# A change to a kernel

A Trainium2 kernel in raw Bass. Each change is traced through the code before it is run; then its result is given, and at the end why.

## The inputs

The reference program's inputs, by name, type and shape:

~~~text
x: float32 [3125, 256]
src: int32 [50000]
dst: int32 [50000]
edge_type_16: int32 [50000]
edge_weight1: float32 [50000, 1]
L0_gnn_w1: float32 [16, 128, 2, 2]
L0_gnn_loop_w1: float32 [256, 256]
L0_gnn_b1: float32 [256]
L0_gnn_w2: float32 [16, 128, 2, 2]
L0_gnn_loop_w2: float32 [256, 256]
L0_gnn_b2: float32 [256]
L0_ffn_Wr: float32 [256, 8]
L0_ffn_br: float32 [8]
L0_ffn_W1: float32 [8, 256, 256]
L0_ffn_b1: float32 [8, 256]
L0_ffn_g1: float32 [8, 256]
L0_ffn_be1: float32 [8, 256]
L0_ffn_m1: float32 [8, 256]
L0_ffn_v1: float32 [8, 256]
L0_ffn_W2: float32 [8, 256, 256]
L0_ffn_b2: float32 [8, 256]
L0_ffn_g2: float32 [8, 256]
L0_ffn_be2: float32 [8, 256]
L0_ffn_m2: float32 [8, 256]
L0_ffn_v2: float32 [8, 256]
L0_ffn_Wo: float32 [8, 256, 256]
L0_ffn_bo: float32 [8, 256]
L1_gnn_W1: float32 [256, 256]
L1_gnn_b1: float32 [256]
L1_gnn_W2: float32 [256, 256]
L1_gnn_att_src: float32 [256]
L1_gnn_att_dst: float32 [256]
L1_gnn_b2: float32 [256]
L1_ffn_Wr: float32 [256, 8]
L1_ffn_br: float32 [8]
L1_ffn_W1: float32 [8, 256, 512]
L1_ffn_b1: float32 [8, 512]
L1_ffn_W2: float32 [8, 512, 256]
L1_ffn_b2: float32 [8, 256]
L1_ffn_gamma: float32 [256]
L1_ffn_beta: float32 [256]
L2_gnn_W_self: float32 [256, 256]
L2_gnn_W_neigh: float32 [256, 256]
L2_ffn_Wg: float32 [256, 8]
L2_ffn_bg: float32 [8]
L2_ffn_W1: float32 [8, 256, 1024]
L2_ffn_b1: float32 [8, 1024]
L2_ffn_W2: float32 [8, 1024, 256]
L2_ffn_b2: float32 [8, 256]
L3_gnn_W1: float32 [256, 256]
L3_gnn_a1_src: float32 [4, 64]
L3_gnn_a1_dst: float32 [4, 64]
L3_gnn_b1: float32 [256]
L3_gnn_ln_g: float32 [256]
L3_gnn_ln_b: float32 [256]
L3_gnn_W2: float32 [256, 256]
L3_gnn_a2_src: float32 [1, 256]
L3_gnn_a2_dst: float32 [1, 256]
L3_gnn_b2: float32 [256]
L3_ffn_attention_mask: float32 [8, 1, 1, 256]
L3_ffn_wr: float32 [256, 1]
L3_ffn_br: float32 [1]
L3_ffn_w1: float32 [256, 1024]
L3_ffn_b1: float32 [1024]
L3_ffn_w2: float32 [1024, 256]
L3_ffn_b2: float32 [256]
~~~

## The kernel

This version passes the check below. Parts that the changes do not touch are left out, as marked.

~~~python
from contextlib import ExitStack
import numpy as np
import concourse.bass as bass
from concourse import mybir
ALU = mybir.AluOpType
ACT = mybir.ActivationFunctionType
AX = mybir.AxisListType.X
F32 = mybir.dt.float32
BF16 = mybir.dt.bfloat16
I32 = mybir.dt.int32
U32 = mybir.dt.uint32
P = 128
D = 256
DC = D // P
N = 3125
NPT = 125
NT = N // NPT
# ... lines 18 to 26 left out
UN = 5
# ... lines 28 to 30 left out
TB = 256
# ... lines 32 to 36 left out
        self.eng, self.sem, self.n = eng, sem, 0
# ... lines 38 to 41 left out
def hold(eng, sem, count):
    eng.wait_ge(sem, count)
    eng.sem_inc(Net.passed[eng.engine], 1)
def start(eng, *sems):
    for sem in sems:
        eng.sem_inc(sem, 1)
def ahead(eng, sem, count):
    hold(eng, sem, count + 1)
class LoopChain:
    def __init__(self, eng, sem, i, per):
        self.eng, self.sem, self.i, self.per, self.n = eng, sem, i, per, 0
    def __call__(self, ins):
        ins.then_inc(self.sem, 1)
        self.n += 1
        hold(self.eng, self.sem, self.i * self.per + self.n)
    def all(self, steps):
        for ins in steps:
            ins.then_inc(self.sem, 1)
        self.n += len(steps)
        hold(self.eng, self.sem, self.i * self.per + self.n)
    def end(self):
        assert self.n == self.per, f"this loop's body makes {self.n} steps, not {self.per}"
# ... lines 64 to 77 left out
    def sem(self, name):
        self.sems.append(self.ctx.enter_context(self.nc.semaphore(f"{self.tag}_{name}")))
        return self.sems[-1]
# ... lines 81 to 93 left out
def setup(K):
    nc = K.nc
    with Phase(nc, "setup") as ph:
# ... lines 97 to 106 left out
        def _(dve):
# ... lines 108 to 114 left out
            dve.tensor_scalar(K.ident[:, :], K.row_f[:, :], K.col_f[:, 0:1], None, ALU.is_equal).then_inc(consts, 1)
# ... lines 116 to 124 left out
def sort_edges(K, rec, addr):
    nc = K.nc
    with Phase(nc, "sort") as ph:
# ... lines 128 to 170 left out
        def _(dve):
# ... lines 172 to 197 left out
            with dve.Fori(0, NT) as b:
                turn = LoopChain(dve, lstep, b, 5)
# ... lines 200 to 204 left out
                turn.end()
# ... lines 206 to 214 left out
            with dve.Fori(0, NT) as b:
                turn = LoopChain(dve, lstep2, b, 2)
# ... lines 217 to 219 left out
                turn.end()
# ... lines 221 to 239 left out
def edge_rows(K):
    nc = K.nc
    CB = KT // 4
    with Phase(nc, "edge_rows") as ph:
# ... lines 244 to 270 left out
        def _(pe):
            pe.wait_ge(taken, 4)
            pe.wait_ge(step, 4)
            for i, rows in enumerate((src_p, K.slot_dst)):
                for c in range(4):
                    pe.transpose(K.ps[0:CB, i * 4 + c, 0:P], rows[:, c * CB:(c + 1) * CB], K.ident[:, :]).then_inc(turned, 1)
# ... lines 277 to 287 left out
def relation_tables(K, tag, w_name, loop_name, pre, pre_steps, norm, scatter=None):
    nc = K.nc
    U = 14
    with Phase(nc, tag) as ph:
        loaded, prep, dchain = ph.sem("loaded"), ph.sem("prep"), ph.sem("dchain")
        s_pre, s_tr, s_xt, s_mm = ph.sem("pre"), ph.sem("tr"), ph.sem("xt"), ph.sem("mm")
# ... lines 294 to 300 left out
        xin, xt = ph.sb("xin", [P, UN, D]), ph.sb("xt", [P, UN, DC, P])
        stage = ph.sb("stage", [P, UN, R, DC, P])
        stats, mv = ph.sb("stats", [P, UN, 6]), ph.sb("mv", [P, UN, 2])
        s_var, s_rstd, s_free = ph.sem("var"), ph.sem("rstd"), ph.sem("free")
        if scatter is not None:
# ... lines 306 to 310 left out
        ps_t = [K.ps[:, 0, 0:D], K.ps[:, 1, 0:D]]
        banks = [2, 3, 4, 5]
        @block.sync
        def _(sp):
# ... lines 315 to 331 left out
            if scatter is not None:
# ... lines 333 to 335 left out
        def _(dve):
# ... lines 337 to 353 left out
            with dve.Fori(0, NT // UN) as it:
                turn = LoopChain(dve, dchain, it, pre_steps)
                if norm:
                    row_stats(turn, dve, stats, mv, [K.x[:, it * UN + u, :] for u in range(UN)])
                    dve.tensor_scalar(mv[:, :, 1], mv[:, :, 1], LN_EPS, None, ALU.add).then_inc(s_var, 1)
                    hold(dve, s_rstd, it + 1)
                    turn(dve.reciprocal(mv[:, :, 1], mv[:, :, 1]))
                for u in range(UN):
                    pre(dve, turn, it * UN + u, u, xin[:, u, :], mv, bias).then_inc(s_pre, 1)
                for u in range(UN):
                    t = it * UN + u
                    ahead(dve, s_free, it)
                    for q in (1, 3, 5, 7, 8):
                        ahead(dve, s_mm, t * NQ + q + 1)
# ... lines 368 to 374 left out
                turn.end()
        @block.scalar
        def _(act):
            start(act, s_xt, ev_act)
            with act.Fori(0, NT // UN) as it:
                if norm:
                    hold(act, s_var, it + 1)
                    act.sqrt(mv[:, :, 1], mv[:, :, 1]).then_inc(s_rstd, 1)
                for u in range(UN):
                    t = it * UN + u
                    hold(act, s_tr, t + 1)
                    if u == 0:
                        ahead(act, s_mm, it * (UN * NQ))
                    act.copy(xt[:, u, :, :], ps_t[u % 2].rearrange("p (c f) -> p c f", c=DC)).then_inc(s_xt, 1)
                    if u == 0:
                        ahead(act, s_free, it)
                    for q in (0, 2, 4, 6):
                        ahead(act, s_mm, t * NQ + q + 1)
# ... lines 393 to 395 left out
        if scatter is not None:
# ... lines 397 to 415 left out
        def _(pe):
            start(pe, s_mm)
            pe.wait_ge(prep, 7 + DC)
            pe.wait_ge(loaded, 64)
            with pe.Fori(0, NT // UN) as it:
                for u in range(UN):
                    t = it * UN + u
                    hold(pe, s_pre, t + 1)
                    ahead(pe, s_xt, t)
                    for c in range(DC):
                        mm = pe.transpose(ps_t[u % 2][:, c * P:(c + 1) * P], xin[:, u, c * P:(c + 1) * P], K.ident[:, :])
                    mm.then_inc(s_tr, 1)
                    ahead(pe, s_xt, t + 1)
                    for q in range(NQ - 1):
# ... lines 430 to 434 left out
                        pe.matmul(K.ps[:, banks[q % 4], :], xt[:, u, c, :],
                                  diag[:, c, rg * 4:rg * 4 + 4, :].rearrange("p r f -> p (r f)"),
                                  start=True, stop=True).then_inc(s_mm, 1)
                    for c in range(DC):
                        mm = pe.matmul(K.ps[:, 6, 0:D], xt[:, u, c, :], w_loop[:, c, :], start=c == 0, stop=c == DC - 1)
                    mm.then_inc(s_mm, 1)
def edge_sum(K, tag, table, rows, weights, count=False, heads=0):
# ... lines 442 to 445 left out
    W = heads * (D // heads + 1) if heads else D
    TCOLS = TW if heads else D
    with Phase(nc, tag) as ph:
        zeroed, s_idx, s_hot, s_mm, s_acc = (ph.sem(n) for n in ("zeroed", "idx", "hot", "mm", "acc"))
# ... lines 450 to 459 left out
        def _(act):
            with act.Fori(0, NG // RING) as it:
                for b in range(RING):
                    g = it * RING + b
                    hold(act, s_mm, (g + 1) * G)
                    act.copy(ring_idx[:, b, :], rows[:, bass.ds(g * G, G)]).then_inc(s_idx, 1)
        @block.gpsimd
        def _(pool):
            if count:
                pool.memset(one_b[:, :], 1.0).then_inc(s_one, 1)
            with pool.Fori(0, NG // RING) as it:
                for b in range(RING):
                    g = it * RING + b
                    hold(pool, s_idx, g + 1)
                    hold(pool, s_mm, (g + 1) * G)
# ... lines 475 to 478 left out
        def one_hot(dve, it, b):
            g = it * RING + b
            hold(dve, s_mm, (g + 1) * G)
            if heads > 1:
                hold(dve, gathered[b], (it + 1) * (16 * G))
            for u in range(G):
                k = g * G + u
                dst = K.slot_dst[:, bass.ds(k, 1)]
                if weights is None or heads > 1:
                    ins = dve.tensor_scalar(hot[:, b, u, :], K.row_f[:, :], dst, None, ALU.is_equal)
                else:
                    w = weights[:, bass.ds(k, 1), 0] if heads else weights[:, bass.ds(k, 1)]
                    ins = dve.tensor_scalar(hot[:, b, u, :], K.row_f[:, :], dst, w, ALU.is_equal, ALU.mult)
                ins.then_inc(s_hot, 1)
                if heads > 1:
                    wide = weights[:, bass.ds(k, 1), :].rearrange("p a h -> p (a h)").unsqueeze(2).to_broadcast([P, heads, W // heads])
                    dve.tensor_tensor(heads_of(msg[:, b, u, :], heads), heads_of(rows_in[:, b, u, :], heads), wide,
                                      ALU.mult).then_inc(s_hot, 1)
                if count:
                    dve.tensor_scalar(hot_b[:, b, u, :], K.row_b[:, :], dst, None, ALU.is_equal).then_inc(s_hot, 1)
        def add(dve, it, b):
            g = it * RING + b
            for q in range(GP):
                n = g * GP + q
                bank = (b * GP + q) % BANKS
                tile = nc.values_load(K.tile_of[0:1, bass.ds(g * G + q * PAIR, 1)], engines=[dve.engine], min_val=0,
                                      max_val=NT - 1, skip_runtime_bounds_check_because="it counts NT - 1 comparisons")
                hold(dve, s_mm, n * PAIR + PAIR + SLOTS)
                hold(dve, s_acc, n + BANKS)
                dve.tensor_tensor(K.acc[:, tile, 0:W], K.acc[:, tile, 0:W], K.ps[:, bank, 0:W], ALU.add).then_inc(s_acc, 1)
                if count:
                    hold(dve, s_deg, n + BANKS)
                    dve.tensor_tensor(K.degree[:, bass.ds(tile, 1)], K.degree[:, bass.ds(tile, 1)],
                                      K.ps[:, bank, D:D + 1], ALU.add).then_inc(s_deg, 1)
        @block.vector
        def _(dve):
            dve.sem_inc(s_acc, BANKS)
            dve.sem_inc(s_deg, BANKS)
            if not heads:
                dve.memset(K.acc[:, :, :], 0.0).then_inc(zeroed, 1)
                if count:
                    dve.memset(K.degree[:, :], 0.0).then_inc(zeroed, 1)
                dve.wait_ge(zeroed, 2 if count else 1)
            with dve.Fori(0, NG // RING) as it:
                ahead = 2 if heads > 1 else RING
                for b in range(RING + ahead):
                    if b < RING:
                        one_hot(dve, it, b)
                    if b >= ahead:
                        add(dve, it, b - ahead)
        @block.tensor
        def _(pe):
            pe.sem_inc(s_mm, SLOTS)
            if count:
                pe.wait_ge(s_one, 1)
            with pe.Fori(0, NG // RING) as it:
                for b in range(RING):
                    g = it * RING + b
                    hold(pe, gathered[b], (it + 1) * (16 * G))
                    hold(pe, s_hot, (g + 1) * (G * per))
                    for q in range(GP):
                        n = g * GP + q
                        bank = (b * GP + q) % BANKS
                        hold(pe, s_acc, n + 1)
                        if count:
                            hold(pe, s_deg, n + 1)
                        for i in range(PAIR):
                            u = q * PAIR + i
                            mm = pe.matmul(K.ps[:, bank, 0:W], hot[:, b, u, :], msg[:, b, u, 0:W],
                                           start=i == 0, stop=i == PAIR - 1)
                            if not count:
                                mm.then_inc(s_mm, 1)
                        for i in range(PAIR if count else 0):
                            u = q * PAIR + i
                            pe.matmul(K.ps[:, bank, D:D + 1], hot_b[:, b, u, :], one_b[:, :], start=i == 0,
                                      stop=i == PAIR - 1, skip_group_check=True).then_inc(s_mm, 1)
def node_pass(K, tag, w_names, vectors, pre, pre_steps, norm=None, post=None, post_steps=0, act_post=None,
              table=None, keep_xt=False, keep_xn=False, batch_post=None, batch_steps=0, gate_cols=0, gates_exp=True,
              ones_cols=None):
    nc = K.nc
# ... lines 559 to 565 stand in the diff
        w_sb = ph.sb("w", [P, DC, max(wide, 1)])
        vec = {n: ph.sb(f"vec_{n}", [P, c]) for n, c in vectors}
        xin, xt = ph.sb("xin", [P, UN, D]), ph.sb("xt", [P, UN, DC, P])
        stats, mv = ph.sb("stats", [P, UN, 6]), ph.sb("mv", [P, UN, 2])
        tools = Net()
        tools.vec, tools.mv, tools.ph, tools.xin = vec, mv, ph, xin
        tools.s_exp, tools.s_sum = s_exp, ph.sem("sum")
        tools.work = ph.sb("work", [P, UN, D])
        tools.work2 = ph.sb("work2", [P, UN, 64])
        tools.small = ph.sb("small", [P, UN, 4])
        block = ph.block()
        n_loads = (len(w_names) + len(vectors)) * 16
        ps_t = [K.ps[:, 0, 0:D], K.ps[:, 1, 0:D]]
        ps_y = [K.ps[:, 2 + u, :] for u in range(UN)]
        has_post, has_act, products = post is not None, act_post is not None, bool(w_names)
        @block.sync
        def _(sp):
            for n, name in enumerate(w_names):
                cols = wide // len(w_names)
                with nc.allow_non_contiguous_dma(reason="a weight vector by partitions"):
                    sp.dma_start(w_sb[:, :, n * cols:(n + 1) * cols],
                                 K.inp[name].rearrange("(c p) n -> p c n", p=P)).then_inc(loaded, 16)
            for name, c in vectors:
                v = K.inp[name]
                v = v.rearrange("h f -> (h f)") if len(v.shape) == 2 else v
                sp.dma_start(vec[name][:, :], v.partition_broadcast(P)).then_inc(loaded, 16)
            if table is not None:
                rows, ready = table
                if ones_cols is not None:
                    sp.wait_ge(s_ones, 1)
                with sp.Fori(0, NT // UN) as it:
                    if has_post:
                        ahead(sp, s_post, (it + 1) * UN)
                    if has_act:
                        ahead(sp, s_apost, (it + 1) * UN)
                    sp.dma_start(rows[bass.ds(it * (UN * P), UN * P), :].rearrange("(t p) f -> p t f", p=P),
                                 ready(it)).then_inc(s_stored, 16)
                sp.wait_ge(s_stored, NT // UN * 16)
        @block.vector
        def _(dve):
            start(dve, s_post)
            if ones_cols is not None:
# ... lines 608 to 625 stand in the diff
                        ahead(dve, s_mm, it * UN + u + 1)
                        post(dve, turn, it * UN + u, u, ps_y[u], tools).then_inc(s_post, 1)
                if batch_post is not None:
# ... lines 629 to 638 stand in the diff
                for u in range(UN):
                    t = it * UN + u
                    hold(act, s_tr, t + 1)
                    if u == 0:
                        if products:
                            ahead(act, s_mm, it * UN)
# ... lines 645 to 650 stand in the diff
                        act_post(act, it * UN + u, u, ps_y[u], tools).then_inc(s_apost, 1)
# ... lines 652 to 657 stand in the diff
                start(pool, s_kept)
                with pool.Fori(0, NT // UN) as it:
                    for u in range(UN):
                        t = it * UN + u
                        if keep_xn:
                            hold(pool, s_pre, t + 1)
                            pool.tensor_copy(K.aux[:, t, :], xin[:, u, :]).then_inc(s_kept, 1)
                        if keep_xt:
                            ahead(pool, s_xt, t + 1)
                            pool.tensor_copy(K.xt[:, :, bass.ds(t * P, P)], xt[:, u, :, :]).then_inc(s_kept, 1)
        @block.tensor
        def _(pe):
            start(pe, s_mm)
# ... lines 671 to 697 stand in the diff
    return pre
def softmax_gates(K, bias_name, cols):
    def batch(dve, turn, it, ps, tools):
        logits = tools.work2[:, :, 0:cols]
        top = tools.small[:, :, 0]
        b = tools.vec[bias_name][:, :].unsqueeze(1).to_broadcast([P, UN, cols])
        turn(dve.tensor_tensor(logits, ps, b, ALU.add))
        turn(dve.tensor_reduce(top, logits, AX, ALU.max))
        dve.tensor_tensor(logits, logits, top.unsqueeze(2).to_broadcast([P, UN, cols]), ALU.subtract).then_inc(tools.s_sum, 1)
        hold(dve, tools.s_exp, it + 1)
        turn(dve.tensor_reduce(top, logits, AX, ALU.add))
        turn(dve.reciprocal(top, top))
        return dve.tensor_tensor(K.gate[:, bass.ds(it * UN, UN), :], logits, top.unsqueeze(2).to_broadcast([P, UN, cols]), ALU.mult)
    return batch
def dense_experts(K, tag):
    nc = K.nc
    NE = 8
    CH = UN * P
    HF = CH // 2
    with Phase(nc, tag) as ph:
        consts, prep, turned = ph.sem("consts"), ph.sem("prep"), ph.sem("turned")
        w_in = [ph.sem("w_in0"), ph.sem("w_in1")]
        s_one, s_h1, s_two, s_h2, s_out, s_add = (ph.sem(n) for n in ("one", "h1", "two", "h2", "out", "add"))
        s_gt, s_gc, s_go, s_fin, s_root = (ph.sem(n) for n in ("gt", "gc", "go", "fin", "root"))
        w1, w2, wo = (ph.sb(n, [P, 2, DC, D]) for n in ("w1", "w2", "wo"))
        bo = ph.sb("bo", [NE, D])
        raw = ph.sb("raw", [P, P])
        raw2 = ph.sb("raw2", [32, P])
        cst = ph.sb("cst", [P, 10, NE, DC])
        h1 = ph.sb("h1", [P, 2, DC, HF])
        h2 = ph.sb("h2", [P, DC, CH])
        gate_t, gate_c, s_copied = ph.sb("gate_t", [NE, 2, P]), ph.sb("gate_c", [P, NE]), ph.sem("copied")
        block = ph.block()
        ES = NE * DC
        order = ["b1", "g1", "be1", "m1", "v1", "b2", "g2", "be2", "m2", "v2"]
        B = {n: cst[:, i, :, :] for i, n in enumerate(order)}
        ps_one = [[K.ps[:, 0, 0:HF], K.ps[:, 1, 0:HF]], [K.ps[:, 2, 0:HF], K.ps[:, 3, 0:HF]]]
        ps_two = [[K.ps[:, 4, 0:HF], K.ps[:, 5, 0:HF]], [K.ps[:, 6, 0:HF], K.ps[:, 7, 0:HF]]]
        ps_out = [K.ps[:, 2, 0:D], K.ps[:, 3, 0:D]]
        NCH = NT // UN
        @block.sync
        def _(sp):
            for i, n in enumerate(order):
                rows = K.inp[f"L0_ffn_{n}"].rearrange("e (c p) -> (e c) p", p=P)
                dst = raw[i * ES:(i + 1) * ES, :] if i < 8 else raw2[(i - 8) * ES:(i - 7) * ES, :]
                sp.dma_start(dst, rows).then_inc(consts, 16)
            sp.dma_start(bo[:, :], K.inp["L0_ffn_bo"]).then_inc(consts, 16)
            with sp.Fori(0, NE // 2) as eo:
                for b in range(2):
                    ahead(sp, s_out, eo * (2 * NT) if b == 0 else eo * (2 * NT))
                    for name, w in (("W1", w1), ("W2", w2), ("Wo", wo)):
                        sp.dma_start(w[:, b, :, :], K.inp[f"L0_ffn_{name}"][bass.ds(eo * 2 + b, 1), :, :].rearrange(
                            "a (c p) n -> p (a c) n", p=P)).then_inc(w_in[b], 16)
        @block.vector
        def _(dve):
            start(dve, s_add, s_gc, s_fin)
            link = Chain(dve, prep)
            dve.wait_ge(turned, 2)
            flat = cst[:, :, :, :].rearrange("p a e c -> p (a e c)")
            link(dve.tensor_copy(flat[:, 0:8 * ES], K.ps[:, 0, 0:P]))
            link(dve.tensor_copy(flat[:, 8 * ES:10 * ES], K.ps[:, 1, 0:2 * ES]))
            for g, b, be, m, v in (("g1", "b1", "be1", "m1", "v1"), ("g2", "b2", "be2", "m2", "v2")):
                link(dve.tensor_scalar(B[v], B[v], 1e-3, None, ALU.add))
            dve.wait_ge(s_root, 2)
            for g, b, be, m, v in (("g1", "b1", "be1", "m1", "v1"), ("g2", "b2", "be2", "m2", "v2")):
                link(dve.reciprocal(B[v], B[v]))
                link(dve.tensor_tensor(B[g], B[g], B[v], ALU.mult))
                link(dve.tensor_tensor(B[b], B[b], B[m], ALU.subtract))
                link(dve.tensor_tensor(B[b], B[b], B[g], ALU.mult))
                link(dve.tensor_tensor(B[be], B[be], B[b], ALU.add))
            with dve.Fori(0, NE) as e:
                with dve.Fori(0, NCH) as ch:
                    n = e * NT + ch * UN
                    for u in range(UN):
                        t = ch * UN + u
                        ahead(dve, s_out, n + u + 1)
                        dve.scalar_tensor_tensor(out=K.x[:, t, :], in0=ps_out[u % 2],
                                                 scalar=K.gate[:, t, bass.ds(e, 1)],
                                                 in1=K.x[:, t, :], op0=ALU.mult, op1=ALU.add).then_inc(s_add, 1)
            with dve.Fori(0, NT) as t:
# ... lines 778 to 806 left out
        def _(pe):
            start(pe, s_two, s_out, s_gt)
            pe.wait_ge(consts, 11 * 16)
            pe.transpose(K.ps[:, 0, 0:P], raw[:, :], K.ident[:, :]).then_inc(turned, 1)
            pe.transpose(K.ps[:, 1, 0:32], raw2[:, :], K.ident[0:32, 0:32]).then_inc(turned, 1)
            pe.wait_ge(prep, 2)
            with pe.Fori(0, NE // 2) as eo:
                for b in range(2):
                    hold(pe, w_in[b], (eo + 1) * 48)
                    with pe.Fori(0, NCH) as ch:
# ... lines 817 to 819 left out
                        for h in range(2):
                            if h == 1:
                                ahead(pe, s_add, m)
                            for oc in range(DC):
                                for c in range(DC):
                                    mm = pe.matmul(ps_one[h][oc], w1[:, b, c, oc * P:(oc + 1) * P],
                                                   K.xt[:, c, bass.ds(ch * CH + h * HF, HF)], start=c == 0, stop=c == DC - 1)
# ... lines 827 to 844 left out
            with pe.Fori(0, NT) as t:
                ahead(pe, s_gc, t)
                hold(pe, s_copied, t + 1)
                pe.transpose(K.ps[0:NE, 0, 0:P], gate_c[:, :], K.ident[:, :]).then_inc(s_gt, 1)
# ... lines 849 to 873 left out
def edge_weights(K, tag, heads, self_tiles):
# ... lines 875 to 878 left out
    NE = KT // GE
# ... lines 880 to 883 left out
    with Phase(nc, tag) as ph:
# ... lines 885 to 887 left out
        s_hot2, s_back, s_logit, s_exp, mchain = (ph.sem(n) for n in ("hot2", "back", "logit", "exp", "mchain"))
# ... lines 889 to 990 left out
        def _(dve):
# ... lines 992 to 999 left out
            with dve.Fori(0, NE // 2) as it:
                turn = LoopChain(dve, lchain, it, 2 * (1 + 2 * (GE // SB) + 2))
# ... lines 1002 to 1040 left out
                turn.end()
            dve.wait_ge(s_red, NE * BK + 2)
            with dve.Fori(0, NT // MU) as it:
                turn = LoopChain(dve, mchain, it, 3 * MU)
# ... lines 1045 to 1050 left out
                turn.end()
# ... lines 1052 to 1066 left out
            with dve.Fori(0, NE // 2) as it:
                turn = LoopChain(dve, lchain2, it, 4)
# ... lines 1069 to 1080 left out
                turn.end()
        @block.tensor
        def _(pe):
# ... lines 1084 to 1087 left out
            with pe.Fori(0, NE // 2) as it:
# ... lines 1089 to 1101 left out
                for b in range(2):
# ... lines 1103 to 1105 left out
                    for j in range(GE // QB):
                        for h in range(H):
# ... lines 1108 to 1110 left out
                            for i in range(QB):
# ... lines 1112 to 1114 left out
                                mm = pe.matmul(bank[:, i * P:(i + 1) * P], ring_e[:, b, u, h:h + 1].to_broadcast([P, P]),
                                               K.ident[:, :], start=False, stop=True)
# ... lines 1117 to 1128 left out
def finish_attention(K, tag, heads, bias_name, relu=False, to_aux=False):
# ... lines 1130 to 1196 left out
def wide_experts(K, tag, turns, pairs, HC, act, load, target):
# ... lines 1198 to 1201 left out
    with Phase(nc, tag) as ph:
# ... lines 1203 to 1251 left out
        def _(pe):
            start(pe, s_out)
            with pe.Fori(0, turns) as eo:
                for b in range(pairs):
                    hold(pe, w_in[b], (eo + 1) * 64)
                    with pe.Fori(0, NCH) as ch:
                        n = ((eo * pairs + b) * NCH + ch) * (HC * 2)
                        m = (eo * pairs + b) * NT + ch * UN
                        for hc in range(HC):
                            for half in range(2):
# ... lines 1262 to 1264 left out
                                for c in range(DC):
                                    mm = pe.matmul(ps_one[q % 4], w1[:, b, c, hc * P:(hc + 1) * P],
                                                   K.xt[:, c, bass.ds(ch * CH + half * HF, HF)], start=c == 0, stop=c == DC - 1)
# ... lines 1268 to 1275 left out
def route_tokens(K, tag):
    nc = K.nc
    NE = 8
    NS = NB_X * TB
    with Phase(nc, tag) as ph:
# ... lines 1281 to 1310 left out
        def _(dve):
# ... lines 1312 to 1328 left out
            wide = [P, NT, NE]
            link(dve.tensor_tensor(incl[:, :, :], incl[:, :, :], tot[:, :, :], ALU.subtract))
            link(dve.tensor_tensor(incl[:, :, :], incl[:, :, :], first[:, :].unsqueeze(1).to_broadcast(wide), ALU.add))
# ... lines 1332 to 1347 left out
            for i in range(2):
                link(dve.tensor_tensor(tmp[:, :, :], slot[:, :, :], s12[:, i, :].unsqueeze(2).to_broadcast(wide), ALU.is_equal))
# ... lines 1350 to 1378 left out
def sorted_experts(K, tag, load, act, HC):
    nc = K.nc
    QT = TB // P
    with Phase(nc, tag) as ph:
        w_in = [ph.sem(f"w_in{b}") for b in range(2)]
        s_tr, s_xt, s_one, s_h, s_out, s_y, s_free = (ph.sem(n) for n in ("tr", "xt", "one", "h", "out", "y", "free"))
# ... lines 1385 to 1387 left out
        xs, xt = ph.sb("xs", [P, 2, QT, D]), ph.sb("xt", [P, 2, DC, TB])
        h, y = ph.sb("h", [P, 2, HC, TB]), ph.sb("y", [P, 2, QT, D])
        block = ph.block()
        ps_t = K.ps[:, 0:DC, 0:TB]
# ... lines 1392 to 1408 left out
        def _(pe):
            pe.sem_inc(s_out, 2 * QT)
            with pe.Fori(0, NB_X // 2) as it:
                for b in range(2):
                    n = it * 2 + b
                    hold(pe, w_in[b], (it + 1) * 80)
                    hold(pe, s_xt, n + 1)
                    for q in range(QT):
                        for c in range(DC):
                            mm = pe.transpose(ps_t[:, c, q * P:(q + 1) * P], xs[:, b, q, c * P:(c + 1) * P], K.ident[:, :])
                    mm.then_inc(s_tr, 1)
                    hold(pe, s_xt, n + 2)
                    for hc in range(HC):
                        hold(pe, s_h, n * HC + hc + 1)
                        for c in range(DC):
                            mm = pe.matmul(ps_one[hc % 4], w1[:, b, c, hc * P:(hc + 1) * P], xt[:, b, c, :],
# ... lines 1425 to 1434 left out
        def _(sc):
            sc.sem_inc(s_xt, 1)
            sc.sem_inc(s_h, 4)
            with sc.Fori(0, NB_X // 2) as it:
                for b in range(2):
                    n = it * 2 + b
                    hold(sc, s_tr, n + 1)
                    hold(sc, s_out, (n + 1) * QT)
                    sc.copy(xt[:, b, :, :], ps_t).then_inc(s_xt, 1)
# ... lines 1444 to 1468 left out
def combine_experts(K, tag):
    nc = K.nc
    with Phase(nc, tag) as ph:
# ... lines 1472 to 1487 left out
        def _(dve):
            dve.sem_inc(s_add, 1)
            with dve.Fori(0, NT // UN) as it:
                turn = LoopChain(dve, lchain, it, 2)
# ... lines 1492 to 1497 left out
                turn.end()
def route_two(K, tag):
    nc = K.nc
    NE, CAP = 8, float(-(-N * 5 // (4 * 8)))
    with Phase(nc, tag) as ph:
# ... lines 1503 to 1526 left out
        def _(dve):
            link = Chain(dve, step)
            real = K.xt[:, :, :].rearrange("p c (t n) -> p c t n", n=P)[:, :, :, 0:NPT]
# ... lines 1530 to 1554 left out
def add_normed(K, tag, gamma_name, beta_name):
    nc = K.nc
    with Phase(nc, tag) as ph:
        loaded, chain, s_var, s_rstd = (ph.sem(n) for n in ("loaded", "chain", "var", "rstd"))
# ... lines 1559 to 1566 left out
        def _(sc):
            with sc.Fori(0, NT // UN) as it:
                hold(sc, s_var, it + 1)
                sc.sqrt(mv[:, :, 1], mv[:, :, 1]).then_inc(s_rstd, 1)
        @block.vector
        def _(dve):
            dve.wait_ge(loaded, 32)
            with dve.Fori(0, NT // UN) as it:
                turn = LoopChain(dve, chain, it, 2 * UN + 1 + 4)
                row_stats(turn, dve, stats, mv, [K.aux[:, it * UN + u, :] for u in range(UN)])
                dve.tensor_scalar(mv[:, :, 1], mv[:, :, 1], LN_EPS, None, ALU.add).then_inc(s_var, 1)
                hold(dve, s_rstd, it + 1)
                turn(dve.reciprocal(mv[:, :, 1], mv[:, :, 1]))
                rows = K.aux[:, bass.ds(it * UN, UN), :]
                wide = [P, UN, D]
                turn(dve.tensor_tensor(rows, rows, mv[:, :, 0].unsqueeze(2).to_broadcast(wide), ALU.subtract))
                turn(dve.tensor_tensor(rows, rows, mv[:, :, 1].unsqueeze(2).to_broadcast(wide), ALU.mult))
                turn(dve.tensor_tensor(rows, rows, gamma[:, :].unsqueeze(1).to_broadcast(wide), ALU.mult))
                x_rows = K.x[:, bass.ds(it * UN, UN), :]
                turn(dve.tensor_tensor(x_rows, x_rows, rows, ALU.add))
                turn.end()
            dve.tensor_tensor(K.x[:, :, :], K.x[:, :, :], beta[:, :].unsqueeze(1).to_broadcast([P, NT, D]), ALU.add)
def top_two_gates(K, bias_name, cols):
    def batch(dve, turn, it, ps, tools):
        logits, best, marked = (tools.work2[:, :, i * 8:i * 8 + 8] for i in range(3))
        top = tools.small[:, :, 0]
        wide = [P, UN, cols]
        b = tools.vec[bias_name][:, :].unsqueeze(1).to_broadcast(wide)
# ... lines 1595 to 1601 left out
        dve.tensor_tensor(logits, logits, top.unsqueeze(2).to_broadcast(wide), ALU.subtract).then_inc(tools.s_sum, 1)
        hold(dve, tools.s_exp, it + 1)
        turn(dve.scalar_tensor_tensor(out=logits, in0=marked, scalar=-BIG, in1=logits, op0=ALU.is_equal, op1=ALU.mult))
        turn(dve.tensor_reduce(top, logits, AX, ALU.add))
        turn(dve.reciprocal(top, top))
        return dve.tensor_tensor(K.gate[:, bass.ds(it * UN, UN), :], logits, top.unsqueeze(2).to_broadcast(wide), ALU.mult)
    return batch, 6 + 2 * UN
def largest_gates(K, tag, count):
    nc = K.nc
    with Phase(nc, tag) as ph:
# ... lines 1612 to 1629 left out
        def _(dve):
            link = Chain(dve, step)
            wide = [P, NT, NPT]
            eye = K.ident[:, 0:NPT].unsqueeze(1).to_broadcast(wide)
            dve.tensor_tensor(diag[:, :, :], eye, K.token_w[:, :].unsqueeze(2).to_broadcast(wide), ALU.mult).then_inc(s_diag, 1)
# ... lines 1635 to 1641 left out
            with dve.Fori(0, NT) as t:
                turn = LoopChain(dve, lchain, t, 3)
# ... lines 1644 to 1649 left out
                turn.end()
# ... lines 1651 to 1663 left out
def build(nc, inp, out, upto=99):
    K = Net()
    K.nc, K.inp = nc, inp
    ctx = ExitStack()
    with ctx:
# ... lines 1669 to 1673 left out
        K.ps = ctx.enter_context(nc.psum_tensor("ps", [P, 8, 512], F32))
        K.x = sb("x_nodes", [P, NT, D])
        K.acc = sb("acc", [P, NT, TW])
        K.loop_out = K.aux = sb("aux", [P, NT, D])
        K.row_f, K.row_b = sb("row_f", [P, P]), sb("row_b", [P, P], BF16)
        K.col_f = sb("col_f", [P, 1])
        K.ident, K.ident_b = sb("ident", [P, P]), sb("ident_b", [P, P], BF16)
        K.before, K.ones = sb("before", [P, P]), sb("ones", [P, P])
        K.tile_of, K.rel_row, K.src_row = (sb(n, [P, KT], I32) for n in ("tile_of", "rel_row", "src_row"))
        K.slot_dst, K.slot_w = sb("slot_dst", [P, KT]), sb("slot_w", [P, KT])
        K.degree = sb("degree", [P, NT])
        K.rec_dram = nc.dram_tensor("rec_dram", [KT * P + EC, 4], F32).ap()
        K.rel_table = nc.dram_tensor("rel_table", [NPAD, R, D], F32).ap()
        K.node_table = nc.dram_tensor("node_table", [NPAD, D], F32).ap()
        K.att_table = nc.dram_tensor("att_table", [NPAD, TW], F32).ap()
        K.dinv = sb("dinv", [P, NT])
        K.pair_rows = nc.dram_tensor("pair_rows", [2, KT, P], BF16).ap()
        rel_rows = K.rel_table.rearrange("n r f -> (n r) f")
        setup(K)
        def pre_norm(dve, turn, t, u, xin, mv, bias):
            return dve.tensor_scalar(xin, K.x[:, t, :], mv[:, u, 0:1], mv[:, u, 1:2], ALU.subtract, ALU.mult)
        def pre_hidden(dve, turn, t, u, xin, mv, bias):
            turn(dve.tensor_tensor(xin, K.acc[:, t, 0:D], bias[:, :], ALU.add))
            turn(dve.tensor_tensor(xin, xin, K.loop_out[:, t, :], ALU.add))
            return dve.tensor_scalar(xin, xin, 0.0, None, ALU.max)
# ... lines 1699 to 1703 left out
        K.src_tile, K.tile_f = sb("src_tile", [P, KT]), sb("tile_f", [P, KT])
        K.in_tile = sb("in_tile", [NT, KT], BF16)
# ... lines 1706 to 1710 left out
        if upto >= 1:
            K.xt = sb("xt_nodes", [P, DC, NPAD])
            K.gate = sb("gate", [P, NT, 8])
            node_pass(K, "prep0", ["L0_ffn_Wr"], [("L0_ffn_br", 8)], normed(K), 0, norm=lambda t: K.x[:, t, :],
                      keep_xt=True, batch_post=softmax_gates(K, "L0_ffn_br", 8), batch_steps=4, gate_cols=8)
            dense_experts(K, "experts0")
        if upto >= 2:
# ... lines 1718 to 1726 left out
            node_pass(K, "gcn", ["L1_gnn_W1"], [], normed(K), 0, norm=lambda t: K.x[:, t, :], post=scaled,
                      table=(K.node_table, aux_rows))
            edge_sum(K, "sum3", K.node_table, K.src_row, None)
            def gcn_out(dve, turn, t, u, xin, tools):
                turn(dve.tensor_tensor(xin, K.acc[:, t, 0:D], K.aux[:, t, :], ALU.add))
                turn(dve.scalar_tensor_tensor(out=xin, in0=xin, scalar=K.dinv[:, bass.ds(t, 1)],
                                              in1=tools.vec["L1_gnn_b1"][:, :], op0=ALU.mult, op1=ALU.add))
                return dve.tensor_scalar(xin, xin, 0.0, None, ALU.max)
            post, act_post, n = attention_rows(K, 1, "L1_gnn_att_src", "L1_gnn_att_dst")
            node_pass(K, "gat1", ["L1_gnn_W2"], [("L1_gnn_b1", D), ("L1_gnn_att_src", D), ("L1_gnn_att_dst", D)],
                      gcn_out, 2, post=post, post_steps=n, act_post=act_post, table=(K.att_table, acc_rows),
# ... lines 1738 to 1741 left out
        if upto >= 3:
            K.pick = sb("pick", [P, 2], I32)
            node_pass(K, "prep1", [], [], normed(K), 0, norm=lambda t: K.x[:, t, :], keep_xt=True, keep_xn=True)
# ... lines 1745 to 1755 left out
        if upto >= 4:
# ... lines 1757 to 1765 left out
            node_pass(K, "sage", ["L2_gnn_W_neigh", "L2_gnn_W_self"], [], normed(K), 0, norm=lambda t: K.x[:, t, :],
                      post=max_k, post_steps=2 + MAXK // 4, table=(K.node_table, aux_rows))
            edge_sum(K, "sum4", K.node_table, K.src_row, None)
            add_mean(K, "res2")
        if upto >= 5:
# ... lines 1771 to 1781 left out
            node_pass(K, "prep2", ["L2_ffn_Wg"], [("L2_ffn_bg", 8)], normed(K), 0, norm=lambda t: K.x[:, t, :],
                      keep_xn=True, batch_post=gates, batch_steps=n, gate_cols=8)
# ... lines 1784 to 1786 left out
        if upto >= 6:
            LOOPED = 1250 // NPT
            post, act_post, n = attention_rows(K, 4, "L3_gnn_a1_src", "L3_gnn_a1_dst")
            node_pass(K, "gat2", ["L3_gnn_W1"], [("L3_gnn_a1_src", D), ("L3_gnn_a1_dst", D)], normed(K), 0,
                      norm=lambda t: K.x[:, t, :], post=post, post_steps=n, act_post=act_post, table=(K.att_table, acc_rows),
# ... lines 1792 to 1795 left out
            def mid_norm(dve, turn, t, u, xin, tools):
                turn(dve.tensor_scalar(xin, K.aux[:, t, :], tools.mv[:, u, 0:1], tools.mv[:, u, 1:2], ALU.subtract, ALU.mult))
                turn(dve.tensor_tensor(xin, xin, tools.vec["L3_gnn_ln_g"][:, :], ALU.mult))
                turn(dve.tensor_tensor(xin, xin, tools.vec["L3_gnn_ln_b"][:, :], ALU.add))
                return dve.tensor_scalar(xin, xin, 0.0, None, ALU.max)
            post, act_post, n = attention_rows(K, 1, "L3_gnn_a2_src", "L3_gnn_a2_dst")
            node_pass(K, "gat3", ["L3_gnn_W2"], [(f"L3_gnn_{v}", D) for v in ("ln_g", "ln_b", "a2_src", "a2_dst")],
                      mid_norm, 3, norm=lambda t: K.aux[:, t, :], post=post, post_steps=n, act_post=act_post,
# ... lines 1804 to 1807 left out
        if upto >= 7:
# ... lines 1809 to 1817 left out
            node_pass(K, "prep3", ["L3_ffn_wr"], [("L3_ffn_br", 1)], normed(K), 0, norm=lambda t: K.x[:, t, :],
                      keep_xt=True, keep_xn=True, batch_post=token_weights, gate_cols=1, gates_exp=False)
# ... lines 1820 to 1839 left out
~~~

## The check

Each version is built for the chip and then run in the instruction-level simulator with its race detector on. The run must end, and the outputs must be finite and agree with the reference within bounds. A version can fail by a data race, a semaphore race, a deadlock, NaN or inf, wrong values, a read of memory that it has not written, or a refusal by the build. The simulator fills memory that was never written with NaN and refuses most reads of bytes that still belong to an earlier tile.

## Change 1, to the kernel above

~~~diff
--- before.py
+++ after.py
@@ -559,7 +559,7 @@
     wide = D * len(w_names) if w_names and not gate_cols else gate_cols
     with Phase(nc, tag) as ph:
         loaded, s_stored = ph.sem("loaded"), ph.sem("stored")
-        dchain, s_var, s_rstd = ph.sem("dchain"), ph.sem("var"), ph.sem("rstd")
+        dchain, bchain, s_var, s_rstd = ph.sem("dchain"), ph.sem("bchain"), ph.sem("var"), ph.sem("rstd")
         s_pre, s_tr, s_xt, s_mm = ph.sem("pre"), ph.sem("tr"), ph.sem("xt"), ph.sem("mm")
         s_ones = ph.sem("ones")
         s_post, s_apost, s_kept, s_exp = ph.sem("post"), ph.sem("apost"), ph.sem("kept"), ph.sem("exp")
@@ -608,18 +608,22 @@
                 dve.memset(ones_cols, 1.0).then_inc(s_ones, 1)
             if n_loads:
                 dve.wait_ge(loaded, n_loads)
-            with dve.Fori(0, NT // UN) as it:
-                turn = LoopChain(dve, dchain, it,
-                                 pre_steps * UN + (2 * UN + 1) * (norm is not None) + post_steps * UN + batch_steps)
+            def front(it):
+                turn = LoopChain(dve, dchain, it, pre_steps * UN + (2 * UN + 1) * (norm is not None))
                 if norm is not None:
                     row_stats(turn, dve, stats, mv, [norm(it * UN + u) for u in range(UN)])
                     dve.tensor_scalar(mv[:, :, 1], mv[:, :, 1], LN_EPS, None, ALU.add).then_inc(s_var, 1)
                     hold(dve, s_rstd, it + 1)
                     turn(dve.reciprocal(mv[:, :, 1], mv[:, :, 1]))
+                if not isinstance(it, int):
+                    hold(dve, s_tr, it * UN)
+                if keep_xn:
+                    ahead(dve, s_kept, it * (UN * 2 if keep_xt else UN))
                 for u in range(UN):
-                    if keep_xn and u == 0:
-                        ahead(dve, s_kept, it * (UN * 2 if keep_xt else UN))
                     pre(dve, turn, it * UN + u, u, xin[:, u, :], tools).then_inc(s_pre, 1)
+                turn.end()
+            def back(it):
+                turn = LoopChain(dve, bchain, it, post_steps * UN + batch_steps)
                 if has_post:
                     ahead(dve, s_post, it * UN)
                     for u in range(UN):
@@ -629,10 +633,15 @@
                     ahead(dve, s_mm, it * UN + UN)
                     batch_post(dve, turn, it, K.ps[:, 2:2 + UN, 0:gate_cols], tools).then_inc(s_post, 1)
                 turn.end()
+            front(0)
+            with dve.Fori(1, NT // UN) as it:
+                front(it)
+                back(it - 1)
+            back(NT // UN - 1)
         @block.scalar
         def _(act):
             start(act, s_xt, s_apost)
-            with act.Fori(0, NT // UN) as it:
+            def front(it):
                 if norm is not None:
                     hold(act, s_var, it + 1)
                     act.sqrt(mv[:, :, 1], mv[:, :, 1]).then_inc(s_rstd, 1)
@@ -645,6 +654,7 @@
                         if keep_xt:
                             ahead(act, s_kept, it * (UN * 2 if keep_xn else UN))
                     act.copy(xt[:, u, :, :], ps_t[u % 2].rearrange("p (c f) -> p c f", c=DC)).then_inc(s_xt, 1)
+            def back(it):
                 if has_act:
                     for u in range(UN):
                         ahead(act, *((s_post, it * UN + u + 1) if has_post else (s_mm, it * UN + u + 1)))
@@ -652,6 +662,11 @@
                 if batch_post is not None and gates_exp:
                     hold(act, tools.s_sum, it + 1)
                     act.activation(tools.work2[:, :, 0:gate_cols], tools.work2[:, :, 0:gate_cols], ACT.Exp).then_inc(s_exp, 1)
+            front(0)
+            with act.Fori(1, NT // UN) as it:
+                front(it)
+                back(it - 1)
+            back(NT // UN - 1)
         if keep_xt or keep_xn:
             @block.gpsimd
             def _(pool):
@@ -671,27 +686,25 @@
             if n_loads:
                 pe.wait_ge(loaded, n_loads)
             with pe.Fori(0, NT // UN) as it:
-                for u in range(UN + 1):
-                    if u < UN:
-                        t = it * UN + u
-                        hold(pe, s_pre, t + 1)
-                        ahead(pe, s_xt, t - 1 if u > 1 else it * UN)
-                        for c in range(DC):
-                            mm = pe.transpose(ps_t[u % 2][:, c * P:(c + 1) * P], xin[:, u, c * P:(c + 1) * P], K.ident[:, :])
-                        mm.then_inc(s_tr, 1)
-                    if u > 0 and products:
-                        v = u - 1
-                        ahead(pe, s_xt, it * UN + v + 1)
-                        if v == 0:
-                            if has_post:
-                                ahead(pe, s_post, it * UN)
-                            if has_act:
-                                ahead(pe, s_apost, it * UN)
-                            if batch_post is not None:
-                                ahead(pe, s_post, it)
-                        for c in range(DC):
-                            mm = pe.matmul(ps_y[v][:, 0:wide], xt[:, v, c, :], w_sb[:, c, :], start=c == 0, stop=c == DC - 1)
-                        mm.then_inc(s_mm, 1)
+                for u in range(UN):
+                    t = it * UN + u
+                    hold(pe, s_pre, t + 1)
+                    ahead(pe, s_xt, t - 1 if u > 1 else it * UN)
+                    for c in range(DC):
+                        mm = pe.transpose(ps_t[u % 2][:, c * P:(c + 1) * P], xin[:, u, c * P:(c + 1) * P], K.ident[:, :])
+                    mm.then_inc(s_tr, 1)
+                for u in range(UN if products else 0):
+                    ahead(pe, s_xt, it * UN + u + 1)
+                    if u == 0:
+                        if has_post:
+                            ahead(pe, s_post, it * UN)
+                        if has_act:
+                            ahead(pe, s_apost, it * UN)
+                        if batch_post is not None:
+                            ahead(pe, s_post, it)
+                    for c in range(DC):
+                        mm = pe.matmul(ps_y[u][:, 0:wide], xt[:, u, c, :], w_sb[:, c, :], start=c == 0, stop=c == DC - 1)
+                    mm.then_inc(s_mm, 1)
 def normed(K):
     def pre(dve, turn, t, u, xin, tools):
         return dve.tensor_scalar(xin, K.x[:, t, :], tools.mv[:, u, 0:1], tools.mv[:, u, 1:2], ALU.subtract, ALU.mult)
~~~

### Trace

1. The hunks in order.
 - Semaphores: `bchain` is added beside `dchain`.
 - DVE front: `front(it)` holds row statistics, the reciprocal and the `pre` steps on `dchain`. It gains `hold(dve, s_tr, it * UN)` and touches `stats`, `mv`, `xin`.
 - DVE back: `back(it)` holds `post` or `batch_post` on `bchain`. It touches banks 2 to 6, `work`, `work2`, `small` and the outputs.
 - DVE order: `front(0)`, then for it = 1..4 `front(it)`, `back(it - 1)`, then `back(4)`.
 - ACT: the same split. Front is the sqrt and the copies into `xt`; back is `act_post` or Exp.
 - PE: five transposes (banks 0 and 1) now all precede the five products (banks 2 to 6) of a batch.

2. Trip counts. NT = 25 and UN = 5, so there are 5 batches. DVE and ACT run fronts 0, 1..4 and backs 0..3, 4. PE runs `Fori(0, 5)`. Every side handles each batch exactly once.

3. Do the chain counts match? With `norm`, front has per = 11 plus `pre_steps * UN`. `add_normed` passes `2 * UN + 1 + 4` for the same `row_stats`, one reciprocal and four more turns, so `row_stats` makes 10 steps and front makes 11. For `front(0)` the waits are 1..11, and for `front(1)` they are 12..22. For gat1, `pre_steps` is 2 and `gcn_out` turns twice, which gives 10. `softmax_gates` turns four times (add, max, sum, reciprocal), and `batch_steps=4`. `back(it - 1)` gives `(it-1) * 4 + n`: 1..4 from the loop's first trip, 5..8 next, and 17..20 in the tail. Sharing one chain would have broken the numbering; two chains keep each monotone.

4. Does the int argument work? `front(0)` calls `hold` with plain ints, `K.x[:, 0, :]` is plain indexing, and in `back(NT // UN - 1)` `bass.ds(20, 5)` is a constant slice. Subtraction from a loop expression is already used in `t - 1 if u > 1`. `isinstance(it, int)` only drops a wait for 0. `ahead(dve, s_kept, 0)` waits for 1, which `start(pool, s_kept)` supplies.

5. Is `xin` overwritten while PE reads it? `front(1)` writes `xin[:, 0, :]` after `s_tr >= 5`. `s_tr` rises on the last transpose of each u. The TensorE page of the Trainium skill states that MATMULs start and complete in program order, so 5 means all ten transposes of batch 0 are done. At `front(4)` the wait is 20. The earlier code relied on product waits in the post; those now come too late, and this new hold replaces them.

6. Is `xin` overwritten while Pool reads it? In prep1 (`keep_xn` and `keep_xt`), `front(1)` waits `s_kept >= 11`, and Pool adds 10 per batch plus the start. In prep2 (`keep_xn` only) the wait is 6 with 5 per batch. Both cover all of batch 0. ACT's overwrite of `xt` still waits for `s_kept` at `it * 10` or `it * 5`, plus 1, and for `s_mm` when there are products.

7. Is `mv` overwritten while a `pre` still reads it? `front(0)` ends with `pre(u=4)` reading `mv[:, 4, :]`, and `front(1)` starts `row_stats` at once. The `row_stats` body is left out, but in it `stats` is written before `mv` is derived from it, through `turn`. Each wait on `dchain` there is met by an instruction issued after the `pre`. The PSUM page calls VectorE's queue strict FIFO, and the VectorE page says the next op, unless it is not held, does not start until the pipe empties, with the warning that this is no fence for a read after a write. Here the hazard is a write after a read, with a completed later instruction between the two. The sqrt on ACT waits for `s_var`, and the reciprocal waits for `s_rstd`; `pre` follows `turn(dve.reciprocal(...))`. Closed.

8. PE's transposes on banks 0 and 1. u = 0 and 1 need `s_xt >= it * 5 + 1`, which is all copies of earlier batches. u = 2 needs `it * 5 + 2`, the copy of u = 0 from bank 0. u = 3 needs `it * 5 + 3`, the copy of u = 1 from bank 1. u = 4 needs the copy of u = 2. No bank is written while ACT reads it.

9. Products on banks 2 to 6. `mm(it, u)` needs `s_xt >= it*5 + u + 2`, which is its own copy. At u = 0 of batch 1 it needs `s_post >= 6` for posts, or `>= 2` for a batch post, and `s_apost >= 6`. These are exactly `back(0)` on DVE and ACT. `back(0)` post u waits `s_mm >= u + 2`; a batch post waits for 6. No reader shares a bank with a writer.

10. Can this lock? Suppose has_act. `mm(1)` waits for ACT `back(0)`, which stands behind the copies of ACT `front(1)`. Those need `s_tr` 6..10 and `s_mm >= 6`. PE issues tr(1) after mm(0) and before mm(1), so both arrive. With the old interleaving, the product at v = 0 of batch 1 stood before transpose u = 2, and the copy of u = 2 would never come; the PE hunk removes that cycle. DVE `front(1)` needs `s_rstd >= 2`, from the sqrt that opens ACT `front(1)`, with only `front(0)` before it.

11. The Exp path. DVE `back(0)` waits `s_exp >= 1`. ACT does Exp in its `back(0)`, after `front(1)`, whose copies need `s_pre` 6..10 from DVE `front(1)`, already issued. Middle trip: DVE `front(2)` needs `s_rstd >= 3`, from ACT `front(2)`, behind ACT `back(0)`, which needs only `s_sum >= 1` or posts of batch 0. ACT's first copy of batch 2 needs `s_mm >= 11`, hence mm(1), hence DVE `back(0)`; all are earlier. Last: DVE `back(4)` waits `s_mm >= 26`, and mm(4) needs `back(3)`, issued before. PE tr(4) needs `front(4)`, also before. No cycle.

12. Scratch between DVE and ACT. `back(1)` on DVE may overwrite `work` or `work2` that ACT `back(0)` reads. `back(1)` waits for mm(1), which waits for `s_apost >= 6`. For Exp, DVE itself waited on `s_exp`. Closed.

13. Node arrays. gat1's front reads `K.acc[:, t, 0:D]` of batch it, while back deals with batch it - 1. `softmax_gates` writes `K.gate` at `bass.ds(it * UN, UN)` with its own batch index. The sp stores still wait for `(it + 1) * UN` posts plus one. No printed `pre` reads what a printed back of another batch writes.

14. Is `xin` used in a back? `tools.xin` is handed out, and a post using it as scratch would now hit the next batch's rows under PE's transposes. The printed batch functions use only `work2`, `small` and `vec`. The bodies of `attention_rows`, `max_k`, `scaled` and `token_weights` are left out; no printed line writes `tools.xin`.

15. Weighing. No fault follows from the printed lines. The riskiest new access is the `pre` write of `xin` in `front(it)` before `back(it - 1)`; `hold(dve, s_tr, it * UN)` closes it, together with the `s_kept` wait. The possible deadlock is closed by moving all transposes ahead of the products. The remaining risk is a data race through `tools.xin` in an unprinted post. The forecast is that the version passes.

Verdict before the run: it passes the check (chance of passing: 79 in 100).

### Result

The version passed the check.

## Why change 1 passed

A near version deadlocked:

~~~text
DeadlockException: Deadlock detected!
simulate(): machine quiescent with 5 timeline(s) still parked — deadlock:
  Core 0: DVE waits for ACT, ACT waits for DVE.
  The program has branches, so an instruction said to be still to come may never run.
  Core 0: DVE is stuck at I-4328 (EventSemaphore, just before kernel.py:617): prep0_rstd (Sem184) is 1 and must be >= 2. ACT I-4414 (Activation, kernel.py:647) adds 1 on each pass of its loop, and ACT is stuck in that loop at I-4447.
[cut]
~~~

From that version to this one:

~~~diff
--- before.py
+++ after.py
@@ -642,5 +642,5 @@
         def _(act):
             start(act, s_xt, s_apost)
-            with act.Fori(0, NT // UN) as it:
+            def front(it):
                 if norm is not None:
                     hold(act, s_var, it + 1)
@@ -655,4 +655,5 @@
                             ahead(act, s_kept, it * (UN * 2 if keep_xn else UN))
                     act.copy(xt[:, u, :, :], ps_t[u % 2].rearrange("p (c f) -> p c f", c=DC)).then_inc(s_xt, 1)
+            def back(it):
                 if has_act:
                     for u in range(UN):
@@ -662,4 +663,9 @@
                     hold(act, tools.s_sum, it + 1)
                     act.activation(tools.work2[:, :, 0:gate_cols], tools.work2[:, :, 0:gate_cols], ACT.Exp).then_inc(s_exp, 1)
+            front(0)
+            with act.Fori(1, NT // UN) as it:
+                front(it)
+                back(it - 1)
+            back(NT // UN - 1)
         if keep_xt or keep_xn:
             @block.gpsimd
@@ -681,25 +687,23 @@
                 pe.wait_ge(loaded, n_loads)
             with pe.Fori(0, NT // UN) as it:
-                for u in range(UN + 1):
-                    if u < UN:
-                        t = it * UN + u
-                        hold(pe, s_pre, t + 1)
-                        ahead(pe, s_xt, t - 1 if u > 1 else it * UN)
-                        for c in range(DC):
-                            mm = pe.transpose(ps_t[u % 2][:, c * P:(c + 1) * P], xin[:, u, c * P:(c + 1) * P], K.ident[:, :])
-                        mm.then_inc(s_tr, 1)
-                    if u > 0 and products:
-                        v = u - 1
-                        ahead(pe, s_xt, it * UN + v + 1)
-                        if v == 0:
-                            if has_post:
-                                ahead(pe, s_post, it * UN)
-                            if has_act:
-                                ahead(pe, s_apost, it * UN)
-                            if batch_post is not None:
-                                ahead(pe, s_post, it)
-                        for c in range(DC):
-                            mm = pe.matmul(ps_y[v][:, 0:wide], xt[:, v, c, :], w_sb[:, c, :], start=c == 0, stop=c == DC - 1)
-                        mm.then_inc(s_mm, 1)
+                for u in range(UN):
+                    t = it * UN + u
+                    hold(pe, s_pre, t + 1)
+                    ahead(pe, s_xt, t - 1 if u > 1 else it * UN)
+                    for c in range(DC):
+                        mm = pe.transpose(ps_t[u % 2][:, c * P:(c + 1) * P], xin[:, u, c * P:(c + 1) * P], K.ident[:, :])
+                    mm.then_inc(s_tr, 1)
+                for u in range(UN if products else 0):
+                    ahead(pe, s_xt, it * UN + u + 1)
+                    if u == 0:
+                        if has_post:
+                            ahead(pe, s_post, it * UN)
+                        if has_act:
+                            ahead(pe, s_apost, it * UN)
+                        if batch_post is not None:
+                            ahead(pe, s_post, it)
+                    for c in range(DC):
+                        mm = pe.matmul(ps_y[u][:, 0:wide], xt[:, u, c, :], w_sb[:, c, :], start=c == 0, stop=c == DC - 1)
+                    mm.then_inc(s_mm, 1)
 def normed(K):
     def pre(dve, turn, t, u, xin, tools):
~~~

The easiest break was the order in which DVE and ACT meet. DVE now issues `front(it)` before `back(it - 1)`, so at batch 1 it needs `hold(dve, s_rstd, it + 1)`, which is `s_rstd` >= 2, before it issues the batch-0 work that raises `s_sum`.

In the near version ACT kept whole batches. In prep0 its first trip does the sqrt, which brings `s_rstd` to 1, then the copies, then waits at `hold(act, tools.s_sum, it + 1)`. Only DVE `back(0)` can satisfy that. The message shows DVE stuck at "prep0_rstd (Sem184) is 1 and must be >= 2", and "ACT waits for DVE". It does not name I-4447's semaphore. It is likely `s_sum`, the only DVE increment ACT waits for after the sqrt in prep0.

Here ACT runs `front(it)` and then `back(it - 1)`, so the second sqrt precedes the first Exp.

With ACT alone reordered, the old PE loop would close another cycle (not run). Product v = 0 of batch 1 waits for `s_post` >= 2 ahead of transpose u = 2, `s_post` needs the Exp, and the Exp stands behind ACT's copies. The PE hunk puts all five transposes first.

The deciding rule comes from the code: each wait's increment must be reachable in the other engine's program order.

On a chip. No chip run of this version is shown, and a pass in the simulator leaves that open.

The trace in hindsight. The forecast was right. Step 10 decided it: it put the sqrt for `s_rstd` >= 2 at the opening of ACT `front(1)`, "with only `front(0)` before it", and step 11 carried the Exp path to the last batch.

Step 15 is false where it says the possible deadlock "is closed by moving all transposes ahead of the products". That is one of two cycles; the one the near run met is between DVE and ACT and is closed by ACT's `front(it)` before `back(it - 1)`.

Step 7 rested on the left-out `row_stats`, step 13 on the left-out backs and step 14 on the left-out posts. The pass settles their doubts for the simulated program only.

Step 5 is too wide where it says that the earlier code "relied on product waits in the post": prep1 has neither products nor a post, and there the `s_kept` wait, which stands behind the copies into `xt`, already covered the transposes. Step 3's waits of 1..11 are also not shown by the printed lines, because `row_stats` is left out and `LoopChain.all` waits once for several steps; only the total of 11 follows.

To carry over. When one engine's loop is skewed so that the front of batch it precedes the back of batch it - 1, check for every engine that exchanges semaphores with it that its own order raises the front's counts before it waits for the previous back.
